# A change to a kernel

A Trainium2 kernel in raw Bass. Each change is traced through the code before it is run; then its result is given, and at the end why.

## The inputs

The reference program's inputs, by name, type and shape:

~~~text
L0_attn_x: float32 [4, 512, 256]
L0_attn_Wq: float32 [256, 256]
L0_attn_bq: float32 [256]
L0_attn_Wk: float32 [256, 256]
L0_attn_bk: float32 [256]
L0_attn_Wv: float32 [256, 256]
L0_attn_bv: float32 [256]
L0_attn_Wo: float32 [256, 256]
L0_attn_bo: float32 [256]
L0_ffn_Wc: float32 [512, 256]
L0_ffn_temperature: float32 []
L0_ffn_genes: float32 [512, 32]
L0_ffn_Wd: float32 [256, 32]
L0_ffn_Wu: float32 [256, 32]
L0_ffn_norm_w: float32 [256]
L0_ffn_scale: float32 []
L1_attn_w_qkv: float32 [768, 256]
L1_attn_w_swiglu: float32 [2048, 256]
L1_attn_w_out: float32 [256, 1024]
L1_ffn_gate_w: float32 [16, 256]
L1_ffn_w_gate_up: float32 [16, 256, 352]
L1_ffn_w_down: float32 [16, 176, 256]
L1_ffn_shared_gate_up: float32 [256, 704]
L1_ffn_shared_down: float32 [352, 256]
~~~

## The kernel

This version passes the check below. Parts that the changes do not touch are left out, as marked.

~~~python
from contextlib import ExitStack
import numpy as np
import concourse.bass as bass
from concourse import mybir
F32 = mybir.dt.float32
F32R = mybir.dt.float32r
U32 = mybir.dt.uint32
ALU = mybir.AluOpType
ACT = mybir.ActivationFunctionType
AX = mybir.AxisListType.X
P = 128
NB = 4
T = 512
D = 256
NT = T // P
E = 16
EPS = 2.0 ** -23
LN_EPS = 1e-5
LOWEST = -3.4e38
TILES = 47
TW = 48
EW = 2 * 352 + 2 * D
V_BQ, V_BK, V_BV, V_BO, V_NW, V_SC, V_TP = 0, 2, 4, 6, 8, 10, 11
C_LN, C_LNR, C_RMS = 0, 1, 2
C_ID, C_MEAN, C_TRI, C_IOTA, C_TOK, CW = 8, 136, 264, 392, 520, 536
class Queue:
    def __init__(self, name, sem, clock):
        self.name, self.sem, self.clock = name, sem, clock
        self.n, self.ops, self.seen, self.time = 0, [], {}, 0.0
        self.table, self.tick, self.warm, self.slow, self.matmul = None, (0, 0), False, None, None
    def wait(self, *tokens):
        for t in tokens:
            if t is None:
                continue
            self.time = max(self.time, self.clock.get((id(t[0]), t[1]), 0.0))
            sem, value = t
            if self.seen.get(id(sem), 0) < value:
                self.seen[id(sem)] = value
                self.ops.append(lambda e, s=sem, v=value: e.wait_ge(s, v))
    def table_for(self, f):
        for needs, name in (((ACT.Ln,), "natural_log_exp_and_others"), ((ACT.Silu,), "silu_and_others"), ((ACT.Tanh,), "exp_and_others"),
                            ((ACT.Exp,), "natural_log_exp_and_others")):
            if f in needs and self.table not in {ACT.Ln: ("natural_log_exp_and_others",), ACT.Silu: ("silu_and_others",),
                                                 ACT.Tanh: ("exp_and_others", "silu_and_others"),
                                                 ACT.Exp: ("exp_and_others", "natural_log_exp_and_others")}[f]:
                self.ops.append(lambda e: e.preload_act_table_set(name))
                self.table = name
                self.time += 1.28
                return
# ... lines 50 to 70 left out
    def met(self, token, late=0.0):
        t = self.time + late + 0.1
        self.clock[id(token[0]), token[1]] = t
        self.clock["latest"] = max(self.clock["latest"], t)
        return token
    def do(self, waits, fn, *args, **named):
        if self.name == "act":
            self.table_for(args[2])
        self.wait(*waits)
        self.n += 1
        self.spend(fn, args, named)
        self.ops.append(lambda e: fn(*args, **named).then_inc(self.sem, 1))
        return self.met((self.sem, self.n))
    def run(self, waits, fn, *args, **named):
        if self.name == "act":
            self.table_for(args[2])
        self.wait(*waits)
        self.spend(fn, args, named)
        self.ops.append(lambda e: fn(*args, **named))
    def dma(self, waits, out, in_, sem, count):
        self.wait(*waits)
        self.ops.append(lambda e: e.dma_start(out, in_).then_inc(sem, 16))
        return self.met((sem, 16 * count), 2.5)
    def now(self):
        return (self.sem, self.n)
    def play(self, e):
        for op in self.ops:
            op(e)
BLOCKED = "blocked"
class Place:
    def __init__(self, t, r=None, sem=None):
        self.t, self.r, self.sem, self.turns, self.free, self.held = t, r, sem, 0, [], False
    def done(self, *tokens):
        assert self.held
        self.free, self.held = list(tokens), False
class Ring:
    def __init__(self, places):
        self.order = list(places)
    def take(self):
        for i, p in enumerate(self.order):
            if not p.held:
                self.order.append(self.order.pop(i))
                p.held = True
                return p
        return None
def take(*rings):
    while True:
        for r in rings:
            p = r.take()
            if p:
                return p
        yield BLOCKED
class Streams:
    def __init__(self, clock, pe):
        self.clock, self.pe, self.all = clock, pe, []
    def add(self, gen, bias=0.0, time=None, filler=False, parent=None):
        s = {"gen": gen, "time": self.clock["latest"] if time is None else time, "bias": bias, "parent": parent,
             "children": 0, "blocked": False, "filler": filler}
        self.all.append(s)
        return s
    def key(self, s):
        return (max(s["time"], self.pe.time) if s["filler"] else s["time"]) + s["bias"]
    def step(self):
        ready = [s for s in self.all if not s["children"] and not s["blocked"]]
        assert ready, "every stream stands by"
        s = min(ready, key=self.key)
        self.clock["latest"] = s["time"]
        y = next(s["gen"], "end")
        s["time"] = self.clock["latest"]
        if y == BLOCKED:
            s["blocked"] = True
        else:
            for o in self.all:
                if o["blocked"]:
                    o["blocked"] = False
                    o["time"] = max(o["time"], s["time"] - 2)
        if y == "end":
            self.all.remove(s)
            p = s["parent"]
            if p:
                p["children"] -= 1
                p["time"] = max(p["time"], s["time"])
        elif isinstance(y, list):
            s["children"] = len(y)
            for g in y:
                self.add(g, s["bias"], s["time"], s["filler"], s)
    def run(self, *until):
        while any(s in self.all for s in until):
            self.step()
def build(nc, x, vec, cst, wqkv0, wo0, wc, genes, wdu, wqkv1, wsg, wout, gate, sgu, sdn, gu, dn, part_d, out):
    with ExitStack() as ctx:
        base = nc.sbuf_base + (-nc.sbuf_base) % 32
        arena = ctx.enter_context(nc.sbuf_tensor("arena", [P, 53180], F32))
        at = [0]
        def put(name, words, dt=F32, parts=P):
            t = nc.alloc_sbuf_tensor_at(name, [parts, words], dt, offset=base + 4 * at[0])
            at[0] += words + (-words) % 8
            assert at[0] <= 53180, at
            return t
        def sem(name):
            return ctx.enter_context(nc.semaphore(name))
        clock = {"latest": 0.0}
        pe, act, dve, pool, sp = (Queue(n, sem(f"s_{n}"), clock) for n in ("pe", "act", "dve", "pool", "sp"))
        V, A, G, M = nc.vector, nc.scalar, nc.gpsimd, nc.tensor
        pe.matmul, dve.slow = M.matmul, V.reciprocal
        bank_ring = Ring([Place(ctx.enter_context(nc.psum_tensor(f"bank{i}", [P, 512], F32))) for i in range(8)])
        def bank():
            return take(bank_ring)
        W = {}
        def weight(name, ap, words, parts=P):
            W[name] = (put("w_" + name, words, parts=parts), sem("d_" + name), ap)
        def slot(name):
            o = at[0]
            f = put(name, 1024)
            r = nc.alloc_sbuf_tensor_at(name + "r", [P, 1024], F32R, offset=base + 4 * o)
            return Place(f[:, :].rearrange("p (c t) -> p c t", c=2), r[:, :].rearrange("p (c t) -> p c t", c=2))
        for name, ap, words in (("wqkv0", wqkv0, 1536), ("wc", wc, 1024), ("wo0", wo0, 512), ("genes", genes, 384)):
            weight(name, ap, words)
        weight("wdu", wdu, 512, 96)
        wdu_r = put("wdu_r", 512, F32R, 96)
        weight("wqkv1", wqkv1, 1536)
        front_slots = Ring([slot(f"sf{i}") for i in range(8)])
        route_slots = Ring(front_slots.order[5:])
        assert at[0] <= 12 * EW
        at[0] = 12 * EW
        late_slots = Ring([slot(f"sl{i}") for i in range(4)])
        at[0] = E * EW
        mw = nc.alloc_sbuf_tensor_at("mw", [P, E * EW], F32, offset=base)
        s_mw = [sem(f"d_mw{i}") for i in range(8)]
        slots = Ring([slot(f"sg{i}") for i in range(4)])
        h_slots = Ring([slot(f"sh{i}") for i in range(4)])
        weight("cst", cst, CW)
        weight("vec", vec, 12)
        weight("gate", gate, 2 * E)
        pairs = {n: (put(n + "_h", k, F32R), put(n + "_l", k, F32R)) for n, k in (("wsg", 4096), ("wout", 2048), ("sgu", 1408), ("sdn", 768))}
        res = put("rows", 16 * D)
        rows_ = res[:, :].rearrange("p (i d) -> p i d", d=D)
        misc = put("misc", 64)
        m8s = [put(f"m8{i}", 32) for i in range(2)]
        nbs = [put(f"nb{i}", 8) for i in range(2)]
        g_m = put("g_m", 4)
        g_s = put("g_s", 64)
        g_8 = put("g_8", 32)
        g_i = put("g_i", 32, U32)
        g_f = put("g_f", 8)
        hot = put("hot", 2 * 256)
        gval = put("gval", 32)
        slot_i = put("slot_i", 32, U32)
        slot_q = put("slot_q", 64, U32)
        slot_f = put("slot_f", 64)
        tab = put("tab", TW, U32)
        eoff = put("eoff", TW, U32)
        e_n = put("e_n", 96)
        e_u = put("e_u", 32, U32)
        def cells(name, n, words, parts=P):
            return Ring([Place(put(f"{name}{i}", words, parts=parts)) for i in range(n)])
        def dma_cells(name, n, words):
            r = cells(name, n, words)
            for i, p in enumerate(r.order):
                p.sem = sem(f"d_{name}{i}")
            return r
        xg = dma_cells("xg", 3, D)
        m_xt = cells("m_xt", 2, D)
        m_h = cells("m_h", 3, 176)
        m_ht = cells("m_ht", 2, D, 88)
        m_y = dma_cells("m_y", 2, D)
        s_x = [sem(f"d_x{i}") for i in range(NB)]
        s_xn = [sem(f"d_xn{i}") for i in range(NB)]
        s_st = [sem(f"d_st{i}") for i in range(9)]
        s_out = [sem(f"d_out{i}") for i in range(NB)]
        s_part = sem("d_part")
        s_ga = [sem(f"d_ga{i}") for i in range(32)]
        xn_d = nc.dram_tensor("xn_rows", (NB * T, D), F32).ap()
        y_d = nc.dram_tensor("y_rows", (TILES * P, D), F32).ap()
        c_t = W["cst"][0]
        ident = c_t[:, C_ID:C_ID + P]
        mean = c_t[:, C_MEAN:C_MEAN + P]
        tri = c_t[:, C_TRI:C_TRI + P]
        iota = c_t[:, C_IOTA:C_IOTA + P]
        tokid = c_t[:, C_TOK:C_TOK + 16]
        def w(name, inner=None):
            t = W[name][0][:, :]
            return t if inner is None else t.rearrange("p (c n) -> p c n", n=inner)
        def pair(name, inner):
            return [t[:, :].rearrange("p (c n) -> p c n", n=inner) for t in pairs[name]]
        def arrived(name):
            return (W[name][1], 16)
        def col(i):
            return w("vec")[:, i:i + 1]
        def con(i):
            return c_t[:, i:i + 1]
        def load(name):
            t, s, ap = W[name]
            sp.dma([], t[:, :], ap, s, 1)
        def product(out_, terms, *waits):
            pe.wait(*waits)
            for i, (a, b) in enumerate(terms):
                first, last = i == 0, i == len(terms) - 1
                if last:
                    return pe.do([], M.matmul, out_, a, b, start=first, stop=last)
                pe.run([], M.matmul, out_, a, b, start=first, stop=last)
        def three(ah, al, bh, bl):
            return [(ah, bh), (al, bh), (ah, bl)]
        def wide(ap):
            return ap[:, None, :].broadcast_to([P, 2, T])
        def split(src, t, *rings):
            h = yield from take(*rings)
            l = yield from take(*rings)
            for c in range(2):
                t1 = act.do([t, *h.free], A.activation, h.r[:, c, :], src[:, c, :], ACT.Copy)
                yield
                t2 = pool.do([t1, *l.free], G.tensor_tensor, l.r[:, c, :], src[:, c, :], h.r[:, c, :].bitcast(F32), ALU.subtract)
                yield
            return h, l, t2
        def chain(*gens):
            for g in gens:
                yield from g
        FR = [front_slots, late_slots, slots, h_slots]
        def norm(src, t_src, fold):
            m = yield from bank()
            sq = yield from take(*FR)
            if fold:
                t = pool.do([*t_src, *sq.free], G.tensor_tensor, sq.t[:, 0, :], src[:, 0, :], src[:, 1, :], ALU.add)
                yield
                t = product(m.t[:, :], [(mean, sq.t[:, 0, :])], t, *m.free)
                yield
            else:
                t = product(m.t[:, :], [(mean, src[:, c, :]) for c in range(2)], *t_src, *m.free)
                yield
            xc = yield from take(*FR)
            t_xc = dve.do([t, *xc.free], V.tensor_tensor, xc.t, src, wide(m.t[:, :]), ALU.subtract)
            yield
            m.done(t_xc)
            yield
            t = act.do([t_xc, t, *sq.free], A.activation, sq.t, xc.t, ACT.Square)
            yield
            v = yield from bank()
            if fold:
                t = pool.do([t], G.tensor_tensor, sq.t[:, 0, :], sq.t[:, 0, :], sq.t[:, 1, :], ALU.add)
                yield
                t = product(v.t[:, :], [(mean, sq.t[:, 0, :])], t, *v.free)
                yield
            else:
                t = product(v.t[:, :], [(mean, sq.t[:, c, :]) for c in range(2)], t, *v.free)
                yield
            sq.done(t)
            yield
            r = yield from take(*FR)
            act.do([t, *r.free], A.activation, r.t[:, 0, :], v.t[:, :], ACT.Ln, bias=con(C_LN))
            yield
            t = act.do([], A.activation, r.t[:, 1, :], v.t[:, :], ACT.Ln, bias=con(C_LNR), scale=1.0 + EPS)
            yield
            v.done(t)
            t_r = act.do([t], A.activation, r.t, r.t, ACT.Exp, scale=-0.5)
            yield
            return xc, t_xc, r, t_r
        def scan(dst, src, init, *waits):
            for c in range(2):
                t = dve.do(waits, V.tensor_tensor_scan, dst[:, c, :], src[:, c, :], src[:, c, :], init, ALU.add, ALU.bypass)
            return t
        xsl, xtok = {}, {}
        def fetch(b):
            s = yield from take(*FR)
            xsl[b] = s
            xtok[b] = sp.dma(s.free, s.t, x[b], s_x[b], 1)
            yield
        em_free, top_last, scaled = [None, None], [None, None], [None, None]
        t_mgate = [None]
        state = {}
        def front(b, fold=True):
            yield from fetch(b)
            src, t_src = xsl[b], xtok[b]
            m8, nb = m8s[b % 2], nbs[b % 2]
            xc, t_xc, r, t_r = yield from norm(src.t, [t_src, arrived("cst")], fold)
            xn = yield from take(*FR)
            xnn = yield from take(*FR)
            t_xn = dve.do([t_r, *xn.free], V.tensor_tensor, xn.t, xc.t, wide(r.t[:, 0, :]), ALU.mult)
            yield
            for c in range(2):
                t_xnn = dve.do([arrived("vec"), *xnn.free], V.scalar_tensor_tensor, xnn.t[:, c, :], xc.t[:, c, :], col(V_NW + c), r.t[:, 1, :], ALU.mult, ALU.mult)
                yield
            xc.done(t_xnn)
            r.done(t_xnn)
            yield
            ets = [(yield from take(*FR)), (yield from take(*FR))]
            last, t_q = {}, [None]
            def top(i):
                b_ = yield from bank()
                t = product(b_.t[:, :], [(xnn.t[:, c, i * P:(i + 1) * P], w("wc", 512)[:, c, :]) for c in range(2)], arrived("wc"), t_xnn, *b_.free)
                yield
                wk = yield from take(*FR)
                wt, em = wk.t[:, 0, :], wk.t[:, 1, :]
                t = dve.do([t, top_last[b % 2]], V.max, m8[:, 0:8], b_.t[:, :])
                yield
                t1 = dve.do([t, t_it, em_free[b % 2]], V.tensor_scalar, nb[:, 0:1], m8[:, 0:1], nit, None, ALU.mult)
                yield
                t = dve.do([*wk.free], V.match_replace, wt, m8[:, 0:8], b_.t[:, :], LOWEST)
                yield
                t_e = act.do([t1, t], A.activation, em, b_.t[:, :], ACT.Exp, bias=nb[:, 0:1], scale=it)
                yield
                em_free[b % 2] = t_e
                b_.done(t_e)
                yield
                for k in range(1, 4):
                    t = dve.do([t], V.max, m8[:, 8 * k:8 * k + 8], wt)
                    yield
                    t = dve.do([t], V.match_replace, wt, m8[:, 8 * k:8 * k + 8], wt, LOWEST)
                    yield
                t = dve.do([t, t_e], V.scalar_tensor_tensor, em, wt, LOWEST / 1.1, em, ALU.is_le, ALU.mult, accum_out=nb[:, 1:2])
                yield
                top_last[b % 2] = t
                t = dve.do([t, scaled[b % 2]], V.reciprocal, nb[:, 2:3], nb[:, 1:2])
                yield
                t = pool.do([t], G.tensor_scalar, em, em, nb[:, 2:3], 1.0, ALU.mult, ALU.mult)
                yield
                scaled[b % 2] = t
                yield
                b_ = yield from bank()
                pe.wait(t, *b_.free)
                for g in range(4):
                    t = pe.do([], M.transpose, b_.t[:, g * P:(g + 1) * P], em[:, g * P:(g + 1) * P], ident)
                wk.done(t)
                for h in range(2):
                    last["et"] = act.do([t, *ets[h].free], A.activation, ets[h].t[:, :, i * P:(i + 1) * P],
                                        b_.t[:, h * 2 * P:(h + 1) * 2 * P].rearrange("p (g t) -> p g t", g=2), ACT.Copy)
                    yield
                b_.done(last["et"])
                yield
            def project(j):
                b_ = yield from bank()
                t = product(b_.t[:, :], [(w("wqkv0", 768)[:, c, j * P:(j + 1) * P], xn.t[:, c, :]) for c in range(2)],
                            arrived("wqkv0"), t_xn, *b_.free)
                return b_, t
            def phi(j0, bias):
                ph = yield from take(*FR)
                rl = yield from take(*FR)
                for j in range(2):
                    b_, t = yield from project(j0 + j)
                    t_q[0] = t
                    act.do([t, arrived("vec"), *ph.free], A.activation, ph.t[:, j, :], b_.t[:, :], ACT.Exp, bias=col(bias + j))
                    yield
                    t = act.do([*rl.free], A.activation, rl.t[:, j, :], b_.t[:, :], ACT.Relu, bias=col(bias + j))
                    yield
                    b_.done(t)
# ... lines 415 to 419 left out
            def attend():
                phk, t_phk = yield from phi(2, V_BK)
                pv = yield from take(*FR)
                for j in range(2):
                    b_, t = yield from project(4 + j)
                    t_pv = dve.do([t, t_phk, *pv.free], V.scalar_tensor_tensor, pv.t[:, j, :], b_.t[:, :], col(V_BV + j), phk.t[:, j, :], ALU.add, ALU.mult)
                    yield
                    b_.done(t_pv)
                    yield
                phk.done(t_pv)
                kv = yield from take(*FR)
                t_kv = scan(kv.t, pv.t, 0.0, t_pv, *kv.free)
                pv.done(t_kv)
                phq, t_phq = yield from phi(0, V_BQ)
                xn.done(t_q[0])
                t = dve.do([t_phq, t_kv], V.scalar_tensor_tensor, kv.t, phq.t, 0.25, kv.t, ALU.mult, ALU.mult)
                yield
                phq.done(t)
                last["ctx"] = (kv, t)
                yield
            def tops():
                for i in range(NT):
                    yield from top(i)
            yield [attend(), tops()]
            kv, t_ctx = last["ctx"]
            t_et = last["et"]
            b_ = yield from bank()
            t = product(b_.t[0:96, :], [(w("genes", 96)[:, g, :], ets[g // 2].t[:, g % 2, :]) for g in range(4)], arrived("genes"), t_et, *b_.free)
            yield
            for s in ets:
                s.done(t)
            x_ = yield from take(*FR)
            xr_ = x_.r[0:96, 0, :]
            t = act.do([t, *x_.free], A.activation, xr_, b_.t[0:96, :], ACT.Copy)
            yield
            t_ex = dve.do([t], V.tensor_tensor, x_.r[64:96, 0, :], b_.t[64:96, :], x_.r[64:96, 0, :].bitcast(F32), ALU.subtract)
            yield
            b_.done(t_ex)
            yield
            th = yield from take(*FR)
            up = yield from take(*FR)
            for j in range(2):
                d_ = yield from bank()
                u_ = yield from bank()
                t = product(d_.t[:, :], [(wdu_r[:, j * P:(j + 1) * P], xr_)], t_wdu[0], t_ex, *d_.free)
                yield
                t_t = act.do([t, *th.free], A.activation, th.t[:, j, :], d_.t[:, :], ACT.Tanh)
                yield
                d_.done(t_t)
                t = product(u_.t[:, :], [(wdu_r[:, D + j * P:D + (j + 1) * P], xr_)], *u_.free)
                yield
                t_up = dve.do([t, t_t, *up.free], V.scalar_tensor_tensor, up.t[:, j, :], u_.t[:, :], col(V_SC), th.t[:, j, :], ALU.mult, ALU.mult)
                yield
                u_.done(t_up)
                yield
            x_.done(t)
            th.done(t_up)
            t_up = pool.do([t_up], G.tensor_tensor, up.t, up.t, xnn.t, ALU.mult)
            yield
            xnn.done(t_up)
            x1 = yield from take(*FR)
            t_up = pool.do([t_up], G.tensor_tensor, up.t, up.t, src.t, ALU.add)
            yield
            src.done(t_up)
            for j in range(2):
                b_ = yield from bank()
                t = product(b_.t[:, :], [(w("wo0", D)[:, c, j * P:(j + 1) * P], kv.t[:, c, :]) for c in range(2)], arrived("wo0"), t_ctx, *b_.free)
                yield
                t_x1 = dve.do([t, t_up, *x1.free], V.scalar_tensor_tensor, x1.t[:, j, :], b_.t[:, :], col(V_BO + j), up.t[:, j, :], ALU.add, ALU.add)
                yield
                b_.done(t_x1)
            kv.done(t)
            up.done(t_x1)
            yield
            xc, t_xc, r, t_r = yield from norm(x1.t, [t_x1], fold)
            xn2 = yield from take(*FR)
            xr = yield from take(*FR)
            t_xr = dve.do([t_r, *xr.free], V.tensor_tensor, xr.t, xc.t, wide(r.t[:, 1, :]), ALU.mult)
            yield
            t_xn2 = dve.do([*xn2.free], V.tensor_tensor, xn2.t, xc.t, wide(r.t[:, 0, :]), ALU.mult)
            yield
            xc.done(t_xn2)
            r.done(t_xn2)
            t_s = pool.do([t_xn2], G.tensor_tensor, x1.t, x1.t, xn2.t, ALU.add)
            yield
            yield
            raw = []
            for j in range(2):
                b_ = yield from bank()
                t = product(b_.t[:, :], [(w("wqkv1", 768)[:, c, j * P:(j + 1) * P], xr.t[:, c, :]) for c in range(2)], arrived("wqkv1"), t_xr, *b_.free)
                yield
                raw.append((b_, t))
            yield
            homes = [(late_slots, slots), (slots, late_slots)][b % 2][:1 + (b < 2)]
            def turned():
                t_w = []
                for srct, t0, dst in ((xn2, t_xn2, None), (x1, t_s, rows_)):
                    o = (yield from take(*FR)) if dst is None else None
                    for h in range(2):
                        b_ = yield from bank()
                        pe.wait(t0, *b_.free)
                        for n in range(4):
                            i, c = 2 * h + n // 2, n % 2
                            t = pe.do([], M.transpose, b_.t[:, n * P:(n + 1) * P], srct.t[:, c, i * P:(i + 1) * P], ident)
                        if o:
                            t1 = act.do([t, *o.free], A.activation, o.t[:, h, :], b_.t[:, :], ACT.Copy)
                            yield
                        else:
                            t1 = act.do([t], A.activation, dst[:, 4 * b + 2 * h:4 * b + 2 * h + 2, :], b_.t[:, :].rearrange("p (i d) -> p i d", d=D), ACT.Copy)
                            yield
                        b_.done(t1)
                        yield
                    last["turned"] = last.get("turned") or t
                    if o:
                        t2 = sp.dma([t1], xn_d[b * T:(b + 1) * T, :].rearrange("(i p) d -> p i d", p=P), o.t.rearrange("p h (i d) -> p (h i) d", d=D), s_xn[b], 1)
                        o.done(t2)
                        t_w.append(t2)
                    else:
                        x1.done(t)
                        state["rows", b] = t1
                state["xn", b] = t_w[0]
            def gates():
                while b and ("hot", b - 1) not in state:
                    yield BLOCKED
                t_before = state.get(("hot", b - 1))
                b_ = yield from bank()
                pe.wait(arrived("gate"), t_xn2, *b_.free)
                for i in range(NT):
                    t = product(b_.t[:, i * E:(i + 1) * E], [(xn2.t[:, c, i * P:(i + 1) * P], w("gate", E)[:, c, :]) for c in range(2)])
                    yield
                last["gate"] = t
                def v3(tt, n=E):
                    return tt.rearrange("p (i e) -> p i e", e=n)
                gl, gs, g8 = v3(b_.t[:, 0:NT * E]), v3(g_s[:, :]), v3(g_8[:, :], 8)
                gm = g_m[:, 0:4, None].broadcast_to([P, NT, E])
                t = dve.do([t, t_before], V.tensor_reduce, g_m[:, 0:4], gl, AX, ALU.max)
                yield
                t = dve.do([t], V.tensor_tensor, gs, gl, gm, ALU.subtract)
                yield
                b_.done(t)
                t = act.do([t], A.activation, gs, gs, ACT.Exp)
                yield
                yield
                t = dve.do([t], V.tensor_reduce, g_m[:, 0:4], gs, AX, ALU.add)
                yield
                t = dve.do([t], V.reciprocal, g_m[:, 0:4], g_m[:, 0:4])
                yield
                t = dve.do([t], V.tensor_tensor, gs, gs, gm, ALU.mult)
                yield
                for i in range(NT):
                    t1 = dve.do([t], V.max, g8[:, i, :], gs[:, i, :])
                    yield
                for i in range(NT):
                    t = dve.do([t1], V.max_index, v3(g_i[:, :], 8)[:, i, :], g8[:, i, :], gs[:, i, :])
                    yield
                gv = v3(gval[:, :], 2)[:, 4 * b:4 * b + 4, :]
                dve.do([], V.tensor_copy, gv, g8[:, :, 0:2])
                yield
                t = dve.do([t], V.tensor_copy, v3(g_f[:, :], 2), v3(g_i[:, :], 8)[:, :, 0:2])
                yield
                for k in range(2):
                    ho = v3(hot[:, k * 256 + 64 * b:k * 256 + 64 * b + 64])
                    t1 = dve.do([t], V.tensor_tensor, ho, iota[:, None, 0:E].broadcast_to([P, NT, E]),
                                v3(g_f[:, :], 2)[:, :, k:k + 1].broadcast_to([P, NT, E]), ALU.is_equal)
                    yield
                state["hot", b] = t1
                yield
            t_y2 = {}
            def ykv():
                hat = []
                for n in range(2):
# ... lines 591 to 622 left out
                    sq.done(t1)
                    t1 = act.do([t1], A.activation, h.t, h.t, ACT.Exp, scale=(-1.0, 1.0)[n])
                    yield
                    hat.append((h, t1))
                    yield
                (eq, t_eq), (wk, t_wk) = hat
                wv = yield from take(*FR)
                for j in range(2):
                    b_ = yield from bank()
                    t = product(b_.t[:, :], [(w("wqkv1", 768)[:, c, (4 + j) * P:(5 + j) * P], xr.t[:, c, :]) for c in range(2)], *b_.free)
                    yield
                    t_wv = dve.do([t, t_wk, *wv.free], V.tensor_tensor, wv.t[:, j, :], b_.t[:, :], wk.t[:, j, :], ALU.mult)
                    yield
                    b_.done(t_wv)
                    yield
                xr.done(t)
                kc = yield from take(*FR)
                wc_ = yield from take(*FR)
                t_kc = scan(kc.t, wv.t, 0.0, t_wv, *kc.free)
                t_wc = scan(wc_.t, wk.t, 1e-6, *wc_.free)
                wv.done(t_kc)
                wk.done(t_wc)
                yield
                t = dve.do([t_eq, t_wc], V.scalar_tensor_tensor, eq.t, eq.t, 1.0, wc_.t, ALU.add, ALU.mult)
                yield
                for c in range(2):
                    t = dve.do([t], V.reciprocal, eq.t[:, c, :], eq.t[:, c, :])
                    yield
                    t_y = dve.do([t], V.tensor_tensor, kc.t[:, c, :], kc.t[:, c, :], eq.t[:, c, :], ALU.mult)
                    yield
                    yield
                wc_.done(t_y)
                eq.done(t_y)
                yh, yl, t = yield from split(kc.t, t_y, *homes)
                kc.done(t)
                state["y", b] = (yh, yl, t)
                yield
            def x2():
                xh, xl, t = yield from split(xn2.t, t_xn2, *homes)
                last["x2"] = t
                state["x2", b] = (xh, xl, t)
            yield [ykv(), chain(gates(), turned(), x2())]
            xn2.done(last["x2"], last["gate"], last["turned"])
        HS = {}
        RT = (route_slots,)
        def dense(b, direct, parts=(0, 1)):
            yh, yl, t_y = state["y", b]
            xh, xl, t_x = state["x2", b]
            if 0 in parts:
                state["acc", b] = [(yield from bank()), (yield from bank())]
                for a in state["acc", b]:
                    pe.wait(*a.free)
            acc = state["acc", b]
            H = (h_slots,)
            def chunk(k):
                if k < 8:
                    wn, on, inner, m, n, go, uo, sh, sl, t_s = "wsg", "wout", 2048, P, k, 1024, 0, yh, yl, t_y
                else:
                    wn, on, inner, n, go, uo, sh, sl, t_s = "sgu", "sdn", 704, k - 8, 0, 352, xh, xl, t_x
                    m = min(P, 352 - n * P)
                wh, wl = pair(wn, inner)
# ... lines 684 to 686 left out
                def gather(o):
                    b_ = yield from bank()
                    terms = []
                    for c in range(2):
                        a, al = (z[:, c, o + n * P:o + n * P + m] for z in (wh, wl))
                        terms += three(a, al, sh.r[:, c, :], sl.r[:, c, :])
                    pe.wait(prepared[wn], t_s, *b_.free)
                    for n_, (p, q) in enumerate(terms):
                        t = pe.do([], M.matmul, b_.t[0:m, :], p, q, start=(n_ == 0), stop=(n_ == 5))
                        if n_ % 2:
                            yield
                    return b_, t
# ... lines 699 to 719 left out
                def down():
                    pe.wait(t2, prepared[on])
                    for i in range(NT):
                        yield
                        a = acc[i // 2].t[:, (i % 2) * D:(i % 2 + 1) * D]
                        h0, h1 = (r_.r[0:m, z, i * P:(i + 1) * P] for z in range(2))
                        for z, (p, q) in enumerate(((h0, oh), (h0, ol), (h1, oh))):
                            f = k == 0 and i % 2 == 0 and z == 0
                            t = pe.do([], M.matmul, a, p, q[0:m, n, :], start=f, stop=False, skip_group_check=True)
                    r_.done(t)
                    HS["t"] = t
# ... lines 731 to 737 left out
            if 0 in parts:
                yh.done(t)
                yl.done(t)
            if 1 in parts:
                for k in range(8, 11):
                    late.append((yield from chunk(k)))
                    t = HS["gu"]
                    yield from late.pop(0)
                xh.done(t)
                xl.done(t)
                yield from late.pop(0)
                t0 = HS["t"]
# ... lines 750 to 752 left out
                    yield
                    acc[i].done(t)
                state["rows", b] = t
                state["dense", b] = True
                yield
        def route():
            t_hot = [state["hot", b] for b in range(NB)]
            s0 = yield from take(*RT)
            s1 = yield from take(*RT)
            s2 = yield from take(*RT)
            hk = [hot[:, k * 256:(k + 1) * 256] for k in range(2)]
            mm = s0.t[:, 0, 0:256]
            t = dve.do([*t_hot, *s0.free], V.tensor_tensor, mm, hk[0], hk[1], ALU.add)
            yield
            b_ = yield from bank()
            product(b_.t[:, 0:256], [(tri, mm)], t, *b_.free)
            t = product(b_.t[:, 256:512], [(mean, mm)])
            yield
            def ei(ap):
                return ap.rearrange("p (i e) -> p e i", e=E)
            cnt, inc, bas, pos = s0.t[:, 0, 256:512], s0.t[:, 1, 0:256], s0.t[:, 1, 256:512], s1.t[:, 0, 0:256]
            part = s1.t[:, 0, 256:512]
            t_part = sp.dma(s1.free, part, part_d, s_part, 1)
            def g3(ap):
                return ap.rearrange("p (e i) -> p e i", e=E)
            t = dve.do([t], V.tensor_scalar, g3(cnt), ei(b_.t[:, 256:512]), float(D), None, ALU.mult)
            yield
            t = dve.do([t, t_part], V.tensor_tensor_scan, inc, part, cnt, 0.0, ALU.mult, ALU.add)
            yield
            last = g3(inc)[:, :, E - 1]
            t = dve.do([t], V.tensor_scalar, e_u[:, 0:16], last, 127.0, None, ALU.add)
            yield
            t = dve.do([t], V.tensor_scalar, e_u[:, 16:32], e_u[:, 0:16], 7, None, ALU.logical_shift_right)
            yield
            t = dve.do([t], V.tensor_copy, e_n[:, 0:16], e_u[:, 16:32])
            yield
            t = dve.do([t], V.tensor_tensor_scan, e_n[:, 16:32], e_n[:, 0:16], e_n[:, 0:16], 0.0, ALU.add, ALU.bypass)
            yield
            t_e = t
# ... lines 792 to 857 left out
        def load_experts(a, z, *waits):
            for n in range(a, z):
                s = s_mw[n // 2]
                o = n * EW
                sp.dma(waits, mw[:, o:o + 704], gu[n], s, 2 * (n % 2) + 1)
                state["mw"] = sp.dma([], mw[0:88, o + 704:o + EW], dn[n], s, 2 * (n % 2) + 2)
        y_tok = []
        def moe():
            tiles = [dict() for _ in range(TILES)]
            pe.wait(state["eoff"])
            def fetch_x(j):
                p = yield from take(xg)
                p.turns += 1
                pool.wait(state["tab"], *[state["xn", b] for b in range(NB)], *p.free)
                pool.ops.append(lambda e, p=p, j=j: e.indirect_dma_start(
                    out=p.t[:, :], out_offset=None, in_=xn_d, in_offset=bass.IndirectOffsetOnAxis(ap=tab[:, j:j + 1], axis=0)).then_inc(p.sem, 16))
                tiles[j]["xg"] = (p, (p.sem, 16 * p.turns))
            def turn_x(j):
                p, t = tiles[j]["xg"]
                b_ = yield from bank()
                pe.wait(t, *b_.free)
                for c in range(2):
                    t = pe.do([], M.transpose, b_.t[:, c * P:(c + 1) * P], p.t[:, c * P:(c + 1) * P], ident)
                p.done(t)
                q = yield from take(m_xt)
                t = act.do([t, *q.free], A.activation, q.t[:, :], b_.t[:, 0:2 * P], ACT.Copy)
                yield
                b_.done(t)
                tiles[j]["xt"] = (q, t)
            def up_(j):
# ... lines 888 to 890 left out
                def go(e):
                    r = e.value_load(eoff[0:1, j:j + 1], min_val=0, max_val=(E - 1) * EW)
                    tiles[j]["off"] = r
                    for c in range(2):
                        mm = e.matmul(b_.t[:, 0:352], q.t[:, c * P:(c + 1) * P], mw[:, bass.DynSlice(r + c * 352, 352)], start=(c == 0), stop=(c == 1))
                    mm.then_inc(pe.sem, 1)
                pe.n += 1
                pe.ops.append(go)
# ... lines 899 to 907 left out
            def turn_h(j):
                h, t = tiles[j]["h"]
                b_ = yield from bank()
                pe.wait(t, *b_.free)
                for c in range(2):
                    t = pe.do([], M.transpose, b_.t[0:88, c * P:(c + 1) * P], h.t[:, c * 88:(c + 1) * 88], ident)
                h.done(t)
                q = yield from take(m_ht)
                t = act.do([t, *q.free], A.activation, q.t[:, :], b_.t[0:88, 0:2 * P], ACT.Copy)
                yield
                b_.done(t)
                tiles[j]["ht"] = (q, t)
            def down(j):
# ... lines 921 to 923 left out
                def go(e):
                    r = tiles[j]["off"]
                    for c in range(2):
                        mm = e.matmul(b_.t[:, 0:D], q.t[:, c * P:(c + 1) * P], mw[0:88, bass.DynSlice(r + (704 + c * D), D)], start=(c == 0), stop=(c == 1))
                    mm.then_inc(pe.sem, 1)
                pe.n += 1
                pe.ops.append(go)
# ... lines 931 to 955 left out
        def experts_here(k):
            return [(s, 64) for s in s_mw] if k == 0 else []
        def combine(b):
            got = []
            for i in range(4 * b, 4 * b + 4):
                for k in range(2):
# ... lines 962 to 965 left out
                    o = p.t[:, (n % 4) // 2, (n % 2) * D:(n % 2 + 1) * D]
                    pool.wait(state["slot"], *y_tok, *p.free)
                    s = s_ga[8 * b + n]
                    pool.ops.append(lambda e, o=o, i=i, k=k, s=s: e.indirect_dma_start(
# ... lines 970 to 986 left out
        prepared, t_wdu = {}, [None]
        def prep():
            n = 0
            for name, ap, words in (("wsg", wsg, 4096), ("wout", wout, 2048), ("sgu", sgu, 1408), ("sdn", sdn, 768)):
# ... lines 991 to 1003 left out
                prepared[name] = t
            state["prep"] = True
        load("cst")
        for n in ("vec", "wqkv0", "wc"):
            load(n)
        for n in ("wo0", "genes", "wdu", "wqkv1", "gate"):
            load(n)
        t = dve.do([arrived("vec")], V.tensor_scalar, misc[:, 0:1], col(V_TP), 0.1, None, ALU.max)
        t = dve.do([t], V.reciprocal, misc[:, 1:2], misc[:, 0:1])
        t_it = dve.do([t], V.tensor_scalar, misc[:, 2:3], misc[:, 1:2], -1.0, None, ALU.mult)
        it, nit = misc[:, 1:2], misc[:, 2:3]
        def prep_wdu():
            t = pool.do([arrived("wdu")], G.tensor_copy, wdu_r[:, :], w("wdu"))
            yield
            t_wdu[0] = dve.do([t], V.tensor_tensor, wdu_r[32:64, :], w("wdu")[32:64, :], wdu_r[32:64, :].bitcast(F32), ALU.subtract)
            yield
            yield
        streams = Streams(clock, pe)
        def after(key, gen):
            while key not in state:
                yield BLOCKED
            yield from gen
        def closing():
            load_experts(0, 9, pe.now(), act.now(), dve.now(), pool.now(), *[state["xn", b] for b in range(NB)])
            yield
        FR.remove(h_slots)
        def place():
            return sum(not p.held for r in FR for p in r.order)
        f = [streams.add(front(0, False)), streams.add(chain(prep_wdu(), front(1, False)), 0.0, 5.0)]
        streams.add(prep(), 10.0, 5.0)
        for b in range(2, NB):
            while place() < 8 or f[b - 2] in streams.all:
                streams.step()
            if b == 2:
                d = [streams.add(chain(*[after("prep", after(("y", i), after(("x2", i), dense(i, False)))) for i in range(3)]), 0.0, None, True)]
            f.append(streams.add(front(b, False)))
        streams.run(f[2], f[3])
        print("FRONTS", clock["latest"], pe.time, act.time, dve.time, pool.time)
        for _ in closing():
            pass
        streams.add(route(), -10)
        streams.run(*d)
        load_experts(12, E, pe.now(), act.now(), dve.now(), pool.now())
        m = streams.add(moe())
        streams.run(m)
        print("MOE", clock["latest"], pe.time, act.time, dve.time, pool.time)
        d = streams.add(dense(3, True))
        c = [streams.add(chain(*[combine(b) for b in range(NB)]))]
        streams.run(d, *c)
        print("END", clock["latest"], pe.time, act.time, dve.time, pool.time)
        sp.wait(*[state["out", b] for b in range(NB)])
        block = ctx.enter_context(nc.Block())
        @block.sync
        def _(e):
            sp.play(e)
        @block.tensor
        def _(e):
            pe.play(e)
        @block.scalar
        def _(e):
            act.play(e)
        @block.vector
        def _(e):
            dve.play(e)
        @block.gpsimd
        def _(e):
            pool.play(e)
def rows(a, n=P):
    return a.reshape(-1, n, a.shape[-1]).transpose(1, 0, 2).reshape(n, -1)
def kernel(**inputs):
# ... lines 1074 to 1078 left out
    def cols(v):
        return v.reshape(-1, P).T
# ... lines 1081 to 1116 left out
    for k, v in arrays.items():
        v = _np.ascontiguousarray(v)
        sent["in_" + k] = v
        aps[k] = nc.dram_tensor("in_" + k, v.shape, _mybir.dt.from_np(v.dtype), kind="ExternalInput").ap()
    aps["out"] = nc.dram_tensor("out_0", (NB, T, D), _mybir.dt.float32, kind="ExternalOutput").ap()
# ... lines 1122 to 1125 left out
~~~

## The check

Each version is built for the chip and then run in the instruction-level simulator with its race detector on. The run must end, and the outputs must be finite and agree with the reference within bounds. A version can fail by a data race, a semaphore race, a deadlock, NaN or inf, wrong values, a read of memory that it has not written, or a refusal by the build. The simulator fills memory that was never written with NaN and refuses most reads of bytes that still belong to an earlier tile.

## Change 1, to the kernel above

~~~diff
--- before.py
+++ after.py
@@ -131,6 +131,7 @@
     def key(self, s):
         return (max(s["time"], self.pe.time) if s["filler"] else s["time"]) + s["bias"]
     def step(self):
+        print("X", self.clock["latest"]) if 0 else None
         ready = [s for s in self.all if not s["children"] and not s["blocked"]]
         assert ready, "every stream stands by"
         s = min(ready, key=self.key)
@@ -199,6 +200,8 @@
         s_mw = [sem(f"d_mw{i}") for i in range(8)]
         slots = Ring([slot(f"sg{i}") for i in range(4)])
         h_slots = Ring([slot(f"sh{i}") for i in range(4)])
+        cells_at = at[0]
+        cell_slots = Ring([slot(f"sc{i}") for i in range(3)])
         weight("cst", cst, CW)
         weight("vec", vec, 12)
         weight("gate", gate, 2 * E)
@@ -216,11 +219,8 @@
         hot = put("hot", 2 * 256)
         gval = put("gval", 32)
         slot_i = put("slot_i", 32, U32)
-        slot_q = put("slot_q", 64, U32)
-        slot_f = put("slot_f", 64)
         tab = put("tab", TW, U32)
         eoff = put("eoff", TW, U32)
-        e_n = put("e_n", 96)
         e_u = put("e_u", 32, U32)
         def cells(name, n, words, parts=P):
             return Ring([Place(put(f"{name}{i}", words, parts=parts)) for i in range(n)])
@@ -229,11 +229,17 @@
             for i, p in enumerate(r.order):
                 p.sem = sem(f"d_{name}{i}")
             return r
+        end, at[0] = at[0], cells_at
         xg = dma_cells("xg", 3, D)
         m_xt = cells("m_xt", 2, D)
         m_h = cells("m_h", 3, 176)
         m_ht = cells("m_ht", 2, D, 88)
         m_y = dma_cells("m_y", 2, D)
+        slot_q = put("slot_q", 64, U32)
+        slot_f = put("slot_f", 64)
+        e_n = put("e_n", 96)
+        assert at[0] <= cells_at + 3072
+        at[0] = end
         s_x = [sem(f"d_x{i}") for i in range(NB)]
         s_xn = [sem(f"d_xn{i}") for i in range(NB)]
         s_st = [sem(f"d_st{i}") for i in range(9)]
@@ -282,10 +288,18 @@
                 t2 = pool.do([t1, *l.free], G.tensor_tensor, l.r[:, c, :], src[:, c, :], h.r[:, c, :].bitcast(F32), ALU.subtract)
                 yield
             return h, l, t2
+        def split_here(p, *t):
+            h = yield from take(*FR)
+            for c in range(2):
+                t1 = act.do([*t, *h.free], A.activation, h.r[:, c, :], p.t[:, c, :], ACT.Copy)
+                yield
+                t2 = pool.do([t1], G.tensor_tensor, p.r[:, c, :], p.t[:, c, :], h.r[:, c, :].bitcast(F32), ALU.subtract)
+                yield
+            return h, p, t2
         def chain(*gens):
             for g in gens:
                 yield from g
-        FR = [front_slots, late_slots, slots, h_slots]
+        FR = [front_slots, late_slots, slots, cell_slots]
         def norm(src, t_src, fold):
             m = yield from bank()
             sq = yield from take(*FR)
@@ -344,15 +358,16 @@
             xc, t_xc, r, t_r = yield from norm(src.t, [t_src, arrived("cst")], fold)
             xn = yield from take(*FR)
             xnn = yield from take(*FR)
-            t_xn = dve.do([t_r, *xn.free], V.tensor_tensor, xn.t, xc.t, wide(r.t[:, 0, :]), ALU.mult)
+            t_xn = pool.do([t_r, *xn.free], G.tensor_tensor, xn.t, xc.t, wide(r.t[:, 0, :]), ALU.mult)
             yield
             for c in range(2):
-                t_xnn = dve.do([arrived("vec"), *xnn.free], V.scalar_tensor_tensor, xnn.t[:, c, :], xc.t[:, c, :], col(V_NW + c), r.t[:, 1, :], ALU.mult, ALU.mult)
-                yield
-            xc.done(t_xnn)
-            r.done(t_xnn)
-            yield
-            ets = [(yield from take(*FR)), (yield from take(*FR))]
+                t_xnn = dve.do([arrived("vec"), t_r, *xnn.free], V.scalar_tensor_tensor, xnn.t[:, c, :], xc.t[:, c, :], col(V_NW + c), r.t[:, 1, :], ALU.mult, ALU.mult)
+                yield
+            xc.done(t_xnn, t_xn)
+            r.done(t_xnn, t_xn)
+            yield
+            x_ = yield from take(*FR)
+            xr_ = x_.r[0:96, 0, :]
             last, t_q = {}, [None]
             def top(i):
                 b_ = yield from bank()
@@ -389,12 +404,18 @@
                 pe.wait(t, *b_.free)
                 for g in range(4):
                     t = pe.do([], M.transpose, b_.t[:, g * P:(g + 1) * P], em[:, g * P:(g + 1) * P], ident)
+                t = act.do([t], A.activation, wt, b_.t[:, :], ACT.Copy)
+                b_.done(t)
+                yield
+                b_ = yield from bank()
+                t = product(b_.t[0:96, 0:P], [(w("genes", 96)[:, g, :], wt[:, g * P:(g + 1) * P]) for g in range(4)], arrived("genes"), t, *b_.free)
                 wk.done(t)
-                for h in range(2):
-                    last["et"] = act.do([t, *ets[h].free], A.activation, ets[h].t[:, :, i * P:(i + 1) * P],
-                                        b_.t[:, h * 2 * P:(h + 1) * 2 * P].rearrange("p (g t) -> p g t", g=2), ACT.Copy)
-                    yield
-                b_.done(last["et"])
+                yield
+                t = act.do([t, *x_.free], A.activation, x_.r[0:96, 0, i * P:(i + 1) * P], b_.t[0:96, 0:P], ACT.Copy)
+                yield
+                o = x_.r[64:96, 0, i * P:(i + 1) * P]
+                last["ex"] = dve.do([t], V.tensor_tensor, o, b_.t[64:96, 0:P], o.bitcast(F32), ALU.subtract)
+                b_.done(last["ex"])
                 yield
             def project(j):
                 b_ = yield from bank()
@@ -442,20 +463,7 @@
                     yield from top(i)
             yield [attend(), tops()]
             kv, t_ctx = last["ctx"]
-            t_et = last["et"]
-            b_ = yield from bank()
-            t = product(b_.t[0:96, :], [(w("genes", 96)[:, g, :], ets[g // 2].t[:, g % 2, :]) for g in range(4)], arrived("genes"), t_et, *b_.free)
-            yield
-            for s in ets:
-                s.done(t)
-            x_ = yield from take(*FR)
-            xr_ = x_.r[0:96, 0, :]
-            t = act.do([t, *x_.free], A.activation, xr_, b_.t[0:96, :], ACT.Copy)
-            yield
-            t_ex = dve.do([t], V.tensor_tensor, x_.r[64:96, 0, :], b_.t[64:96, :], x_.r[64:96, 0, :].bitcast(F32), ALU.subtract)
-            yield
-            b_.done(t_ex)
-            yield
+            t_ex = last["ex"]
             th = yield from take(*FR)
             up = yield from take(*FR)
             for j in range(2):
@@ -496,10 +504,10 @@
             xr = yield from take(*FR)
             t_xr = dve.do([t_r, *xr.free], V.tensor_tensor, xr.t, xc.t, wide(r.t[:, 1, :]), ALU.mult)
             yield
-            t_xn2 = dve.do([*xn2.free], V.tensor_tensor, xn2.t, xc.t, wide(r.t[:, 0, :]), ALU.mult)
-            yield
-            xc.done(t_xn2)
-            r.done(t_xn2)
+            t_xn2 = pool.do([t_r, *xn2.free], G.tensor_tensor, xn2.t, xc.t, wide(r.t[:, 0, :]), ALU.mult)
+            yield
+            xc.done(t_xr, t_xn2)
+            r.done(t_xr, t_xn2)
             t_s = pool.do([t_xn2], G.tensor_tensor, x1.t, x1.t, xn2.t, ALU.add)
             yield
             yield
@@ -645,29 +653,44 @@
                 yield
                 t = dve.do([t_eq, t_wc], V.scalar_tensor_tensor, eq.t, eq.t, 1.0, wc_.t, ALU.add, ALU.mult)
                 yield
-                for c in range(2):
-                    t = dve.do([t], V.reciprocal, eq.t[:, c, :], eq.t[:, c, :])
-                    yield
-                    t_y = dve.do([t], V.tensor_tensor, kc.t[:, c, :], kc.t[:, c, :], eq.t[:, c, :], ALU.mult)
-                    yield
-                    yield
+                t = act.do([t], A.activation, eq.t, eq.t, ACT.Ln)
+                yield
+                t = act.do([t], A.activation, eq.t, eq.t, ACT.Exp, scale=-1.0)
+                yield
+                t_y = dve.do([t], V.tensor_tensor, kc.t, kc.t, eq.t, ALU.mult)
+                yield
                 wc_.done(t_y)
                 eq.done(t_y)
-                yh, yl, t = yield from split(kc.t, t_y, *homes)
-                kc.done(t)
-                state["y", b] = (yh, yl, t)
+                if b < 2:
+                    state["y", b] = (kc, t_y)
+                else:
+                    yh, yl, t = yield from split(kc.t, t_y, *homes)
+                    kc.done(t)
+                    state["y", b] = (yh, yl, t)
                 yield
             def x2():
-                xh, xl, t = yield from split(xn2.t, t_xn2, *homes)
-                last["x2"] = t
-                state["x2", b] = (xh, xl, t)
+                if b < 2:
+                    state["x2", b] = (xn2, t_xn2)
+                else:
+                    xh, xl, t = yield from split(xn2.t, t_xn2, *homes)
+                    last["x2"] = t
+                    state["x2", b] = (xh, xl, t)
+                yield
             yield [ykv(), chain(gates(), turned(), x2())]
-            xn2.done(last["x2"], last["gate"], last["turned"])
+            if b < 2:
+                state["x2", b] += (last["gate"], last["turned"])
+                state["front", b] = True
+            else:
+                xn2.done(last["x2"], last["gate"], last["turned"])
         HS = {}
         RT = (route_slots,)
         def dense(b, direct, parts=(0, 1)):
-            yh, yl, t_y = state["y", b]
-            xh, xl, t_x = state["x2", b]
+            if b < 2:
+                yh, yl, t_y = yield from split_here(*state["y", b])
+                xh, xl, t_x = yield from split_here(*state["x2", b])
+            else:
+                yh, yl, t_y = state["y", b]
+                xh, xl, t_x = state["x2", b]
             if 0 in parts:
                 state["acc", b] = [(yield from bank()), (yield from bank())]
                 for a in state["acc", b]:
@@ -762,7 +785,7 @@
             s2 = yield from take(*RT)
             hk = [hot[:, k * 256:(k + 1) * 256] for k in range(2)]
             mm = s0.t[:, 0, 0:256]
-            t = dve.do([*t_hot, *s0.free], V.tensor_tensor, mm, hk[0], hk[1], ALU.add)
+            t = dve.do([*t_hot, *state["closed"], *s0.free], V.tensor_tensor, mm, hk[0], hk[1], ALU.add)
             yield
             b_ = yield from bank()
             product(b_.t[:, 0:256], [(tri, mm)], t, *b_.free)
@@ -1024,9 +1047,12 @@
                 yield BLOCKED
             yield from gen
         def closing():
+            state["closed"] = [pe.now(), act.now(), dve.now(), pool.now()]
+            for ring in (xg, m_xt, m_h, m_ht, m_y):
+                for p in ring.order:
+                    p.free = [pe.now(), act.now(), dve.now(), pool.now()]
             load_experts(0, 9, pe.now(), act.now(), dve.now(), pool.now(), *[state["xn", b] for b in range(NB)])
             yield
-        FR.remove(h_slots)
         def place():
             return sum(not p.held for r in FR for p in r.order)
         f = [streams.add(front(0, False)), streams.add(chain(prep_wdu(), front(1, False)), 0.0, 5.0)]
@@ -1035,7 +1061,7 @@
             while place() < 8 or f[b - 2] in streams.all:
                 streams.step()
             if b == 2:
-                d = [streams.add(chain(*[after("prep", after(("y", i), after(("x2", i), dense(i, False)))) for i in range(3)]), 0.0, None, True)]
+                d = [streams.add(chain(*[after("prep", after(("y", i), after(("x2", i), after(("front", i), dense(i, False)) if i < 2 else dense(i, False)))) for i in range(3)]), 0.0, None, True)]
             f.append(streams.add(front(b, False)))
         streams.run(f[2], f[3])
         print("FRONTS", clock["latest"], pe.time, act.time, dve.time, pool.time)
~~~

### Trace

1. The hunks in order.
 - `step` gains a dead print (`if 0`).
 - Three 1024-word `cell_slots` are placed at `cells_at`. `xg`, `m_xt`, `m_h`, `m_ht`, `m_y`, `slot_q`, `slot_f` and `e_n` move onto the same bytes.
 - `split_here` is new: the high part goes to an `FR` slot and the low part is written in place.
 - `FR` gets `cell_slots` in place of `h_slots`.
 - `t_xn` and `t_xn2` move from Vector to GpSimd.
 - `ets` goes. Each `top(i)` now does the genes product for 128 tokens.
 - `ykv` replaces the reciprocal by Ln and Exp.
 - For b < 2, `y` and `x2` are handed over unsplit, and `dense` splits them.
 - `route` waits on `state["closed"]`, and `closing` resets the cells' `free`.
 - `d` also waits on `("front", i)`.

2. Space. The moved cells take 3·256 + 2·256 + 3·176 + 2·256 + 2·256 = 2832 words. Adding 64 + 64 + 96 gives 3056, within the asserted 3072. The arena runs 16·1216 = 19456, plus eight slots 27648, plus cst/vec/gate 28232, plus pairs 44872, plus rows 48968. The small buffers without the three moved ones bring it to 50008, and the cell slots to 53080. The limit is 53180, so 100 words (400 bytes per partition) remain and the build's assert holds.

3. `t_xn` on GpSimd. Is `xc` ready? Pool waits `t_r`; the Exp follows Square on ScalarE, and Square waited `t_xc`. `t_xnn` now names `t_r` itself, which it formerly inherited from the Vector `t_xn`. `xc.done(t_xnn, t_xn)` and the same for `r` hold both readers. All operands are SBUF, so the rule that GpSimd has no PSUM port, which the Trainium skill's PSUM page states, is met. In the second norm `t_xn2` waits `t_r`, and `xc.done(t_xr, t_xn2)` covers both readers. `t_s` rewrites `x1` after waiting `t_xn2`, whose `t_r` chain follows the subtraction that read `x1`. Ordered.

4. `top(i)`. The transposes fill one bank; ScalarE copies it to `wt`. Is `wt` still being read? Its last reader is the `scalar_tensor_tensor`; the chain reciprocal, Pool scaling, transpose, copy follows it by tokens. The bank is freed by that copy and another is taken. The product is [128,96] against `wt[:, g*P:(g+1)*P]`, giving [96,128] in columns 0:128, with start on g = 0 and stop on g = 3. For i = 0 the copy writes columns 0:128 of `x_.r`, for i = 1 columns 128:256, for i = 3 columns 384:512, so all 512 are written. The Vector subtraction at partitions 64:96 follows each copy. `t_ex = last["ex"]` is the fourth one, and it waits on the fourth ScalarE copy, so the wdu product sees everything. `wk.done(t)` carries the PE token. Closed.

5. Ln and Exp. `eq` is (exp(·) + 1) times a running sum seeded with 1e-6 of exponentials, so it is positive. Ln followed by Exp with scale −1 is the reciprocal. Both functions are in `natural_log_exp_and_others`. The Trainium skill's ScalarE page gives exp a measured error of at most 165 ULP over [1,2), which is a small relative error. Nothing printed points at wrong values, although the bounds are not shown.

6. `split_here` itself. Could Pool overwrite `xn2` while it is still read? `state["x2", b] += (last["gate"], last["turned"])` adds the PE readers, `dense` starts only after `("front", i)`, and ScalarE waits all of them before `t1`. Pool waits `t1` and writes the bytes it reads, element for element. `last["turned"]` is set at the end of the `xn2` pass and so covers both halves. The earlier `t_s` read, on Pool too, is covered through the x1 path: the x1 transposes wait `t_s`, ScalarE's copies wait the transposes, and `t1` comes later on ScalarE. No fault here.

7. Slot lifetime. Weights take 1536+1024+512+384+512+512+1536 = 6016 words, so the front slots are words 6016 to 14208. `load_experts(0, 9, ...)` writes words 0 to 9·1216 = 10944, which covers front slots 0 to 3 and most of slot 4 (10112 to 11136). Its waits are `pe.now()` and its fellows, that is, only instructions already emitted when `closing` runs.

8. What may still live in those slots then? Before, y and x2 of b = 0 and 1 were split into `homes`, in `late_slots` and `slots`, which are outside 0..10944. Front 2 needs all four late slots and front 3 all four of `slots`, so eight held places forced the earlier dense work to release them before the fronts could end. After the change `kc`, `xn2` and the high halves come from `take(*FR)`, which tries `front_slots` first. Front 2 can have its late slots and front 3 its `slots` while `dense(1)` still holds, or has yet to take, front slots.

9. Does another line keep `dense(1)` ahead of `closing`? `streams.run(f[2], f[3])` waits for the fronts alone; `streams.run(*d)` comes after `closing()`. `place() < 8` gates only the start of a front. With 19 places, up to six held for dense work of b = 0 and 1 leave 13, before the four late slots of front 2 and the four `slots` of front 3 are taken, so a shortage may not force completion. `state["closed"]` guards `route`, and the `p.free` reset names tokens already emitted. Neither covers a matmul emitted later, and a `cell_slots` place held by dense would be exposed in the same way to `e_n`.

10. Is it likely to be unfinished? Per dense, 11 chunks of roughly 12 matmuls of 512 columns plus 12 of 256 are about 9200 cycles each, near 42 µs at 2.4 GHz if one column takes a cycle. Two need about 84 µs. Dense is a filler keyed at `pe.time`, so it takes only PE time that the fronts leave. A front itself has about 44 fp32 products of 512 columns. `spend`, `chunk` and much of `dense` are left out, so the schedule cannot be settled exactly.

11. Deadlock check. Front 2 waits for late slots that other holders release at their own ends; dense needs two `FR` places, and only some of the 19 are pinned. No certain cycle appears.

12. Weighing. The arithmetic, operands and local tokens hold. The remaining fault is lifetime: dense work for b = 1 may sit in front slots 0 to 4, or take one, after `closing` has queued the expert loads, and nothing printed orders the load after those later reads. If the build schedule drains `dense(1)` first, the version passes. The forecast leans to a data race between the expert DMA and the dense split operands.

Verdict before the run: it fails with a data race (chance of passing: 43 in 100).

### Result

The version passed the check.

## Why change 1 passed

A near version failed with a data race:

~~~text
RaceCondition: Single-core race (core 0)
READ(sf4_64) without proper synchronization with prior op WRITE(sf4_64) which is DVE instruction #5, but this READ is only synchronized with DVE instructions through #2.
Prior Instruction I-5138 : DVE TensorTensor wait:S[s_pe]>=1 out=[dt.float32@sf4_64_set:[[1024, 128], [1, 1024]]] in=[dt.float32@sf0_56_set:[[1024, 128], [1, 1024]], dt.float32@bank0_set:[[512, 128], [0, 2], [1, 512]]] op=AluOpType.subtract  update:S[s_dve]++1
[cut]
~~~

From that version to this one:

~~~diff
--- before.py
+++ after.py
@@ -362,5 +362,5 @@
             yield
             for c in range(2):
-                t_xnn = dve.do([arrived("vec"), *xnn.free], V.scalar_tensor_tensor, xnn.t[:, c, :], xc.t[:, c, :], col(V_NW + c), r.t[:, 1, :], ALU.mult, ALU.mult)
+                t_xnn = dve.do([arrived("vec"), t_r, *xnn.free], V.scalar_tensor_tensor, xnn.t[:, c, :], xc.t[:, c, :], col(V_NW + c), r.t[:, 1, :], ALU.mult, ALU.mult)
                 yield
             xc.done(t_xnn, t_xn)
~~~

The place most likely to break was the move of `t_xn` to GpSimd. While `t_xn` was a Vector instruction, its wait on `t_r` also covered the next Vector instruction, `t_xnn`. On `pool` that wait is in another queue. `t_xnn` reads `xc.t`, written by Vector's subtract, and `r.t[:, 1, :]`, written by ScalarE. The line holding both is `[arrived("vec"), t_r, *xnn.free]`: `t_r` is the Exp's token, the Exp waits for the Ln work, and that chain goes back through Square, which waited `t_xc`.

The near version lacks just that `t_r`. Its message names DVE #5, the subtract I-5138 that writes `sf4_64`, and a read synchronized only through DVE #2. The reader is cut off, but of the printed readers of `xc.t` Square waits `t_xc` and Pool's `t_xn` waits `t_r`, so only `t_xnn`, the one line that differs, is left. #2 fits the last Vector wait made in the `misc` setup, where `t_it` waits for the reciprocal.

Rule: queue order alone does not make a Vector write visible to a later Vector read, so a wait or an explicit drain is needed. The Trainium skill's VectorE page reports stale reads between consecutive Vector instructions without a semaphore, and the race detector refuses the access.

The race step 12 feared was not reported: as built, no expert load met an unordered dense read. The printed lines alone do not force that order.

On a chip. No chip run of this version is shown, and a pass in the simulator leaves that open.

The trace in hindsight. The forecast was wrong. Steps 8 to 10 and 12 turned a possible lifetime overlap into the prediction: "dense work for b = 1 may sit in front slots 0 to 4". Step 10 leaned to dense(1) outlasting fronts 2 and 3, but weighed only PE work, roughly 84 µs for two denses. The printed front code has a large Vector load as well: four tiles of nine 512-element passes, then about 14336 elements of wide work, near 34 µs per front at one element a cycle, so 68 µs for two before fixed costs. Dense work for b = 0 may also begin while front 1 runs, since `d` is added just before front 2, once front 0 has ended. The two totals are close enough that the overlap was no more than possible, and the ranking should have said so.

Step 3 was right and had the decisive line: it noted that `t_xnn` "formerly inherited" `t_r`. It did not mark this as the riskiest access. The passing run reported no second fault; whether another schedule would have it is not run.

To carry over. When an instruction moves to another engine's queue, list the later instructions on the old queue that relied on its waits, and check that each names the token itself. Do not rank an overlap that depends on schedule length above this without comparing all engines' work.
